# A change to a kernel

A Trainium2 kernel in raw Bass. Each change is traced through the code before it is run; then its result is given, and at the end why.

## The kernel

This version passes the check below. Parts that the changes do not touch are left out, as marked.

~~~python
import itertools
import math
from contextlib import ExitStack
import numpy as np
import concourse.bass as bass
from concourse import mybir
F32 = mybir.dt.float32
BF16 = mybir.dt.bfloat16
I16 = mybir.dt.int16
I32 = mybir.dt.int32
ALU = mybir.AluOpType
ACT = mybir.ActivationFunctionType
AX = mybir.AxisListType
P = 128
N, E = 12500, 412500
DIM, H, D = 64, 4, 8
DH, VD = H * D, DIM // H
ATTR = 18
NB = math.ceil(N / P)
NN = NB * P
CT = 4
CE = CT * P
NU = 8
NS = 4
NCH = math.ceil(E / (CE * NU)) * NU
EP = NCH * CE
NT = NCH * CT
KV = DH + DIM
REC = KV + H
K0, V0 = H, H + DH
ROW = 104
WP = 101
WG = NCH // WP
# ... lines 34 to 36 left out
BIG = 2.0 ** 100
SUM = 4
RB = 4
QB = 8
# ... lines 41 to 72 stand in the diff
               q_rpe_w, q_rpe_b, v_rpe_w, v_rpe_b, out):
    id_dram = nc.dram_tensor("id_dram", (NCH, 3, CE), I16, kind="Internal").ap()
    kv_dram = nc.dram_tensor("kv_dram", (NN, KV), F32, kind="Internal").ap()
    rec_dram = nc.dram_tensor("rec_dram", (RROWS, ROW), F32, kind="Internal").ap()
    qx_dram = nc.dram_tensor("qx_dram", (NN, QX), F32, kind="Internal").ap()
    with ExitStack() as keep:
        def kept(name, shape, dt=F32):
            return keep.enter_context(nc.sbuf_tensor(name, shape, dt))
        T = dict(
            iota_row=kept("iota_row", [P, P], BF16),
            iota_f=kept("iota_f", [P, P]),
            iota_p=kept("iota_p", [P, 1]),
            ident=kept("ident", [P, P]),
            later=kept("later", [P, P]),
# ... lines 87 to 92 stand in the diff
            crowded=kept("crowded", [1, 1], I32),
            outside=kept("outside", [P, 1]),
            more=kept("more", [1, NB], I32),
            win_row=kept("win_row", [1, NCH], I32),
            flag=kept("flag", [1, 1], I32),
        )
        T["qx"] = kept("qx", [P, NB, QX])
        T["qx_ring"] = [T["qx"][:, k, :] for k in range(QB)]
        first = max(SLOTS[t] for t in RANK_OF[::RB])
        T["rec_0"] = T["qx"][:, QB:NB, :].rearrange("p b f -> p (b f)")[:, 0:first * ROW].rearrange("p (s f) -> p s f", f=ROW)
        T["qx_in"] = [keep.enter_context(nc.semaphore(f"qx_in{k}")) for k in range(QB)]
        T["rec_in_0"] = keep.enter_context(nc.semaphore("rec_in0"))
        digits = keep.enter_context(ExitStack())
        T["lo_f"] = digits.enter_context(nc.sbuf_tensor("lo_f", [P, NT], F32))
        T["hi_f"] = digits.enter_context(nc.sbuf_tensor("hi_f", [P, NT], F32))
        T["src_f"] = digits.enter_context(nc.sbuf_tensor("src_f", [P, NT], F32))
# ... lines 109 to 113 left out
def tables_stage(nc, T, xT, src_lin, src_tiles, dst_lin, dst_tiles, qkv_w, qkv_b, k_rpe_w, k_rpe_b,
                 q_rpe_w, q_rpe_b, v_rpe_w, v_rpe_b, id_dram, kv_dram, rec_dram):
    iota_row, iota_f, iota_p, ident, later = (T[k] for k in ("iota_row", "iota_f", "iota_p", "ident", "later"))
    lo_f, hi_f, src_f, qx, room = (T[k] for k in ("lo_f", "hi_f", "src_f", "qx", "room"))
    base, deg, w_attr, win_row, outside = (T[k] for k in ("base", "deg", "w_attr", "win_row", "outside"))
    GT, NG = 64, 4
    GROUPS = -(-NT // GT)
    ROW_TILES = WG * CT
    COLS = ROW_TILES * NEAR
# ... lines 123 to 126 left out
    with ExitStack() as ctx:
        def sb(name, shape, dt=F32):
            return ctx.enter_context(nc.sbuf_tensor(name, shape, dt))
        def sem(name):
            return ctx.enter_context(nc.semaphore(name))
# ... lines 132 to 159 left out
        incl = sb("incl", [P, NB])
# ... lines 161 to 166 left out
        tail = sb("tail", [P, ROW])
        ps_count = ctx.enter_context(nc.psum_tensor("ps_count", [P, 512], F32))
        ps_hist = ctx.enter_context(nc.psum_tensor("ps_hist", [P, 512], F32))
        ps_row = ctx.enter_context(nc.psum_tensor("ps_row", [P, 512], F32))
        ps_x = [ctx.enter_context(nc.psum_tensor(f"ps_x{i}", [P, 8, P], F32)) for i in range(2)]
# ... lines 172 to 175 left out
        w_zero, consts, pool_consts, room_set = (sem(n) for n in ("w_zero", "consts", "pool_consts", "room_set"))
        steps, near_made, near_done = sem("steps"), sem("near_made"), sem("near_done")
# ... lines 178 to 190 left out
        def _(sp):
# ... lines 192 to 223 left out
            for g in range(NXG):
# ... lines 225 to 234 left out
                if g == 9:
                    sp.wait_ge(ids_made, WG + 2)
# ... lines 237 to 243 left out
        def _(pool):
            pool.iota(iota_i[:, :], pattern=[[1, P]], base=0, channel_multiplier=0).then_inc(pool_consts, 1)
            pool.iota(iota_pi[:, :], pattern=[[0, 1]], base=0, channel_multiplier=1).then_inc(pool_consts, 1)
# ... lines 247 to 250 left out
            pool.memset(ident[:, :], 0.0).then_inc(pool_consts, 1)
            pool.memset(later[:, :], 1.0).then_inc(pool_consts, 1)
            pool.wait_ge(pool_consts, 6)
            pool.affine_select(out=ident[:, :], in_=ident[:, :], compare_op=ALU.not_equal, fill=1.0,
                               base=0, pattern=[[-1, P]], channel_multiplier=1).then_inc(pool_consts, 1)
# ... lines 256 to 261 stand in the diff
            pool.wait_ge(org_in, 16)
            pool.tensor_single_scalar(win_row[:, :], origin[0:1, :].rearrange("p (u j) -> p u j", j=CT)[:, :, 0],
                                      float(NN - WIN), ALU.min).then_inc(wins_made, 1)
            pool.wait_ge(src_in, 16)
            pool.tensor_copy(src_f[:, :], src_i[:, :]).then_inc(src_wide, 1)
# ... lines 267 to 273 stand in the diff
            def step(ins):
                nonlocal n
                n += 1
                ins.then_inc(steps, 1)
                dve.wait_ge(steps, n)
            def window_check():
                by_unit = lambda rows: rows[:, :].rearrange("p (g j) -> p g j", j=CT)
                per_unit = minus_win[:, :].unsqueeze(2).broadcast_to((WP, WG, CT))
# ... lines 282 to 308 left out
            for g in range(GROUPS):
                tiles = min(GT, NT - GT * g)
# ... lines 311 to 369 left out
        def _(pe):
            done = 0
            def node_tiles(n):
                nonlocal done
                for b in range(done, min(done + n, NB)):
# ... lines 375 to 379 left out
                    last = nc.tensor.matmul(ps_x[i][:, b % XG, :], xt[i][:, b % XG * P:(b % XG + 1) * P], w_qkv[:, :],
# ... lines 381 to 388 left out
            for q in range(WP):
# ... lines 390 to 392 left out
                last = nc.tensor.matmul(ps_count[0:WP, 0:COLS], pick_row[:, P - 1 - q:P - 1 - q + WP],
# ... lines 394 to 398 left out
            for g in range(LGROUPS):
                pe.wait_ge(hot_made, g + 1)
                for k in range(LG):
                    c = LG * g + k
                    last = nc.tensor.matmul(ps_hist[:, 0:NB], lo_hots[g % 2][:, k // 2, :, k % 2], hi_counts[g % 2][:, k // 2, :, k % 2],
# ... lines 404 to 412 left out
        def _(act):
            def tables(g):
# ... lines 415 to 419 left out
                act.activation(qx[:, XG * g:XG * (g + 1), 0:DH], ps_x[i][:, 0:XG, 0:DH], ACT.Copy,
                               scale=float(D) ** -0.5).then_inc(x_read, 1)
# ... lines 422 to 440 left out
            for g in range(8, NXG):
                tables(g)
            act.wait_ge(narrowed, 2)
# ... lines 444 to 450 stand in the diff
            return ctx.enter_context(nc.sbuf_tensor(name, shape, dt))
        def sem(name):
            return ctx.enter_context(nc.semaphore(name))
        dst_i = sb("dst_i", [P, NT], I32)
        ids_b = [sb(f"ids_b{c}", [P, 3, CE], I16) for c in range(NU)]
        edge_in = [sb(f"edge_in{c}", [P, CE]) for c in range(NU)]
        w_in = [sb(f"w_in{c}", [P, FEAT]) for c in range(NU)]
        kvg = [sb(f"kvg{c}", [P, CT, KV]) for c in range(NS)]
        dst_x = [sb(f"dst_x{c}", [P, CT], I32) for c in range(NU)]
        lo_hotT = [sb(f"lo_hotT{c}", [P, CE]) for c in range(NS)]
        lo_hot = [sb(f"lo_hot{c}", [P, CT, P], BF16) for c in range(NU)]
# ... lines 462 to 476 stand in the diff
        most = sb("most", [NB, 1])
        more_i = sb("more_i", [NB, 1], I32)
        minus_p = sb("minus_p", [P, 1])
        ident_b = sb("ident_b", [P, P], BF16)
        ones_b = sb("ones_b", [P, P], BF16)
        number_b = sb("number_b", [P, P], BF16)
        later_b = sb("later_b", [P, P], BF16)
        one = sb("one", [P, 1])
        rank = [sb(f"rank{c}", [P, CT]) for c in range(NU)]
        first = [sb(f"first{c}", [P, CT]) for c in range(NU)]
        place_i = [sb(f"place_i{c}", [P, CT], I32) for c in range(NU)]
        recs = [sb(f"recs{c}", [P, CT, REC + DH]) for c in range(NU)]
        qk = [sb(f"qk{i}", [P, CT, DH]) for i in range(NS)]
        def pb(name, shape):
            return ctx.enter_context(nc.psum_tensor(name, shape, F32))
# ... lines 492 to 498 stand in the diff
        deg_up, more_steps, more_made, more_out, last_in = (sem(n) for n in ("deg_up", "more_steps", "more_made", "more_out", "last_in"))
        loaded = [sem(f"loaded{c}") for c in range(NU)]
        lo_hotT_made, dst_hotT_made, hots_made, ranked = sem("lo_hotT_made"), sem("dst_hotT_made"), sem("hots_made"), sem("ranked")
# ... lines 502 to 505 left out
        counted, table_ready, looked, placed = sem("counted"), sem("table_ready"), sem("looked"), sem("placed")
        scattered = [sem(f"scattered{c}") for c in range(NU)]
        room_steps = sem("room_steps")
# ... lines 509 to 514 stand in the diff
        LOADED = {False: 0, True: 16 * 3 * (NCH // NU)}
        PARTS = 7
# ... lines 517 to 527 stand in the diff
                step(u, u % NU, u // NU)
        def starts(u, n):
            return isinstance(u, int) and u < n
        def ends(u, n):
            return isinstance(u, int) and u >= NCH - n
        def slot(j, turn, back):
            return (j - back) % NU, turn + (j - back) // NU
        def x_part_in(sp, k):
            b0, b1 = PART * k, PART * (k + 1)
            sp.dma_start(qx[:, b0:b1, DH:DH + DIM], x[P * b0:P * b1, :].rearrange("(b p) f -> p b f", p=P)).then_inc(x_rows, 16)
        def rows_part_out(sp, k):
            b0, b1 = PART * k, PART * (k + 1)
            sp.dma_start(qx_dram[P * b0:P * b1, :].rearrange("(b p) f -> p b f", p=P), qx[:, b0:b1, :]).then_inc(qx_out, 16)
        def load_loop(sp, general):
            z = UNITS[general]
            if general:
                sp.dma_start(dst_i[:, :], dst_tiles).then_inc(dst_in, 16)
            def step(u, j, turn):
                if starts(u, NU) and not general:
                    sp.wait_ge(slots_set[j], 2)
                else:
                    sp.wait_ge(ranked, z + u - NU + 1)
                    sp.wait_ge(feats, z + u - NU + 1)
                at_u = bass.ds(u, 1)
                sp.dma_start(edge_in[j][WIN:WIN + ATTR, :].rearrange("a (j e) -> a j e", j=CT),
                             attr[at_u, :, :].rearrange("u (j a) e -> a (u j) e", j=CT)).then_inc(loaded[j], 16)
                sp.dma_start(ids_b[j][:, :, :], id_dram[at_u, :, :].partition_broadcast(P).rearrange("p a k e -> p (a k) e")).then_inc(loaded[j], 16)
                if not general:
                    w = sp.value_load(win_row[0:1, at_u], min_val=0, max_val=NN - WIN)
                    sp.dma_start(w_in[j][0:WIN, 0:KV], kv_dram[bass.ds(w, WIN), :]).then_inc(loaded[j], 16)
                    if starts(u, NU + PARTS) and u >= NU:
                        x_part_in(sp, u - NU)
                    if ends(u, PARTS):
                        if u == NCH - PARTS:
                            sp.wait_ge(x_rows, 16 * PARTS)
                            sp.wait_ge(based, 1)
                        rows_part_out(sp, u - (NCH - PARTS))
            steps(sp, step)
        def send_loop(pool, general):
# ... lines 567 to 582 left out
            def step(u, j, turn):
                if general:
                    if not starts(u, NS):
                        pool.wait_ge(feats, z + u - NS + 1)
                    gather(u, j, turn)
                if not starts(u, LAG):
                    send(u - LAG, slot(j, turn, LAG)[0])
# ... lines 590 to 593 left out
        def vector_loop(dve, general):
            z = UNITS[general]
            def at_dst(u, j):
                if general:
                    dve.tensor_copy(dst_x[j][:, :], dst_i[:, bass.ds(u * CT, CT)]).then_inc(dst_hotT_made, 1)
            def hots(u, j):
                tiles = bass.ds(u * CT, CT)
                dve.tensor_tensor(lo_hot[j][:, :, :], lo_f[:, tiles].unsqueeze(2).broadcast_to((P, CT, P)),
                                  ps_const[:, 0:1, :].broadcast_to((P, CT, P)), ALU.is_equal)
# ... lines 603 to 615 stand in the diff
            def pick(u, j, m):
# ... lines 617 to 623 stand in the diff
            def place(u, j):
                dve.wait_ge(kv_copied, z + u + 1)
                dve.wait_ge(placed, z + u + 1)
                dve.wait_ge(ranked, z + u + 1)
                dve.scalar_tensor_tensor(place_i[j][:, :], first[j][:, :], float(EP + P), rank[j][:, :], ALU.min, ALU.add).then_inc(filled, 1)
                dve.tensor_tensor(qk[j % NS][:, :, :], recs[j][:, :, REC:REC + DH], recs[j][:, :, K0:V0], ALU.mult).then_inc(dotted, 1)
            def total(u, j):
                dve.wait_ge(dotted, z + u + 1)
                dve.tensor_reduce(recs[j][:, :, 0:H], qk[j % NS][:, :, :].rearrange("p j (h d) -> p j h d", h=H),
                                  AX.X, ALU.add).then_inc(totalled, 1)
            def picks(u, j):
                for m in range(CT):
                    pick(u, j, m)
# ... lines 637 to 655 stand in the diff
                prepare(1, 1)
                at = lambda u: u % NU
                for u in range(HEAD - 4):
                    picks(u, at(u))
                    place(u, at(u))
                    total(u, at(u))
                    ranks(u + 1, at(u + 1), (u + 1) // NU)
# ... lines 663 to 667 left out
                for v in (u + 2, u + 3):
                    ranks(v, at(v), v // NU)
                    prepare(v, at(v))
                total(u, at(u))
                picks(u + 1, at(u + 1))
                for v in (u + 4, u + 5):
                    ranks(v, at(v), v // NU)
                    prepare(v, at(v))
                place(u + 1, at(u + 1))
# ... lines 677 to 688 stand in the diff
                    last = nc.tensor.matmul(ps_cnt[:, 0:NB], lo_hot[j][:, m, :], hi_hot[j][:, m, :], start=False, stop=False,
# ... lines 690 to 701 stand in the diff
                if general:
                    pe.wait_ge(kv_got[j], 16 * CT * turn + 16 * CT)
                else:
                    pe.wait_ge(dst_hotT_made, u + 1)
                if not starts(u, 2):
                    pe.wait_ge(kv_copied, z + u - 1)
                for m in range(CT):
                    tile = slice(P * m, P * (m + 1))
                    if general:
                        nc.tensor.matmul(ps_feat[j % 2][:, m, :], edge_in[j][WIN:K_ROWS, tile], w_in[j][WIN:K_ROWS, :],
                                         start=True, stop=False)
                        last = nc.tensor.matmul(ps_feat[j % 2][:, m, 0:KV], ident[:, :], kvg[j % NS][:, m, :], start=False, stop=True)
                    else:
# ... lines 715 to 721 stand in the diff
                act.wait_ge(feats, z + u + 1)
                if general or not starts(u, NU):
                    act.wait_ge(scattered[j], (16 * sent[j] if general else 0) + 16 * CT * turn)
                act.activation(recs[j][:, :, K0:REC + DH], ps_feat[j % 2][:, :, :], ACT.Copy).then_inc(kv_copied, 1)
            def offsets(u, j, turn):
                act.wait_ge(loaded[j], LOADED[general] + LOADS[general] * turn + LOADS[general])
                if not starts(u, NS):
                    act.wait_ge(looked, z + u - NS + 1)
                act.activation(lo_hotT[j % NS][:, :], ids_b[j][:, 0, :], ACT.Abs, bias=minus_p[:, 0:1]).then_inc(lo_off, 1)
                if not general:
                    act.activation(edge_in[j][0:WIN, :], ids_b[j][0:WIN, 2, :], ACT.Abs, bias=minus_p[0:WIN, 0:1]).then_inc(dst_off, 1)
            def turned(u, j):
                act.wait_ge(lo_off, z + u + 1)
                act.activation(lo_hotT[j % NS][:, :], lo_hotT[j % NS][:, :], ACT.Relu, scale=-1.0, bias=one[:, 0:1]).then_inc(lo_hotT_made, 1)
# ... lines 736 to 739 left out
            def step(u, j, turn):
                ahead, ahead_turn = slot(j, turn, -2)
                soon = starts(u, 3)
                if not ends(u, 2) and not soon:
                    offsets(u + 2, ahead, ahead_turn)
                act.wait_ge(counted, z + u + 1)
                act.activation(free_rec[(j + 1) % 2][:, :], ps_cnt[:, 0:NB], ACT.Copy).then_inc(table_ready, 1)
                if soon:
                    records(u, j, turn)
                    offsets(u + 2, ahead, ahead_turn)
                if not ends(u, 2):
                    turned(u + 2, ahead)
                if not starts(u, 4):
                    before, before_turn = slot(j, turn, 1)
                    records(u - 1, before, before_turn)
            for u in range(2):
                offsets(u, u, 0)
# ... lines 757 to 788 stand in the diff
                nonlocal n
                n += 1
                ins.then_inc(room_steps, 1)
                dve.wait_ge(room_steps, n)
            step(dve.tensor_tensor(beyond[:, :], ranked_deg[:, :], room[:, :], ALU.is_gt))
            step(dve.reduce_max(any_beyond[:, :], beyond[:, :], AX.X))
            dve.sem_inc(beyond_made, 1)
# ... lines 796 to 798 left out
        def in_doubt(eng, again):
            eng.wait_ge(wrong_made, 2)
# ... lines 801 to 803 left out
        def passes_by_tile(dve, turn):
            dve.wait_ge(deg_up, turn + 1)
            dve.reduce_max(most[:, :], ps_look[1][0:NB, 0, :], AX.X).then_inc(more_steps, 1)
            dve.wait_ge(more_steps, 3 * turn + 1)
# ... lines 808 to 820 left out
        def compare(dve):
            n = 0
            def step(ins):
                nonlocal n
                n += 1
                ins.then_inc(wrong_steps, 1)
                dve.wait_ge(wrong_steps, n)
# ... lines 828 to 835 left out
            dve.sem_inc(wrong_made, 1)
# ... lines 837 to 839 left out
        def again_vector(dve):
            n = 8
            def step(ins):
                nonlocal n
                n += 1
                ins.then_inc(wrong_steps, 1)
                dve.wait_ge(wrong_steps, n)
            step(dve.tensor_copy(deg[:, :], true_deg[:, :]))
            step(dve.memset(beyond[:, :], 1.0))
            step(dve.tensor_tensor_scan(incl[:, :], beyond[:, :], deg[:, :], 0.0, ALU.mult, ALU.add))
            step(dve.tensor_tensor(column[:, :], incl[:, :], deg[:, :], ALU.subtract))
            dve.sem_inc(true_sums, 1)
            dve.wait_ge(true_rows, 1)
            step(dve.tensor_copy(real[:, :], ps_look[0][:, 0, 0:1]))
            dve.tensor_scalar(base[:, :], column[:, :], real[:, 0:1], None, ALU.add).then_inc(true_based, 1)
# ... lines 855 to 867 stand in the diff
            act.activation(free_rec[0][:, :], base[:, :], ACT.Copy).then_inc(table_ready, 1)
            act.wait_ge(qx_out, 16 * PARTS)
            act.activation(qx[:, :, QX - 1:QX].bitcast(I32).rearrange("p b a -> p (b a)"), base[:, :], ACT.Copy).then_inc(based, 1)
# ... lines 871 to 879 left out
        def again_pool(pool):
# ... lines 881 to 883 left out
            for j in range(NU):
                pool.wait_ge(scattered[j], 16 * sent[j] + 16 * CT * (NCH // NU))
# ... lines 886 to 895 left out
        def _(pool):
# ... lines 897 to 912 left out
            pool.wait_ge(T["qx_in"][0], 16)
            pool.indirect_dma_start(T["rec_0"][:, 0:SLOTS[RANK_OF[0]], :].rearrange("p s f -> p (s f)"), None, rec_dram[:, :],
                                    bass.IndirectOffsetOnAxis(T["qx_ring"][0][:, QX - 1:QX].bitcast(I32), 0)).then_inc(T["rec_in_0"], 16)
        @block.vector
        def _(dve):
            dve.memset(edge_in[0][WIN:WIN + 32, :], 1.0).then_inc(slots_set[0], 1)
            dve.tensor_copy(w_in[0][:, :], w_attr[:, :]).then_inc(slots_set[0], 1)
            dve.tensor_scalar(minus_p[:, :], iota_p[:, :], -1.0, None, ALU.mult).then_inc(biases, 1)
            dve.memset(one[:, :], 1.0).then_inc(biases, 1)
            dve.tensor_copy(ident_b[:, :], ident[:, :]).then_inc(const_in, 1)
            dve.memset(ones_b[:, :], 1.0).then_inc(const_in, 1)
            dve.tensor_copy(number_b[:, :], iota_p[:, :].broadcast_to((P, P))).then_inc(const_in, 1)
            dve.tensor_copy(later_b[:, :], later[:, :]).then_inc(const_in, 1)
            dve.wait_ge(consts_up, 1)
            passes_by_tile(dve, 0)
            vector_loop(dve, False)
            compare(dve)
            in_doubt(dve, again_vector)
# ... lines 931 to 942 stand in the diff
                             stop=True).then_inc(wrong_summed, 1)
            in_doubt(pe, again_tensor)
            pe.wait_ge(beyond_made, 1)
            nc.tensor.matmul(ps_look[0][0:1, 0, 0:1], any_beyond[:, 0:1], one_col[:, 0:1], start=True,
                             stop=True).then_inc(beyond_summed, 1)
        @block.scalar
        def _(act):
            act.activation(free_rec[0][:, :], base[:, :], ACT.Copy).then_inc(table_ready, 1)
            act.activation(qx[:, :, QX - 1:QX].bitcast(I32).rearrange("p b a -> p (b a)"), base[:, :], ACT.Copy).then_inc(based, 1)
# ... lines 952 to 954 left out
def attend_stage(nc, T, rec_dram, qx_dram, out):
    iota_row, iota_p, iota_f, ident, base, deg, more = (T[k] for k in ("iota_row", "iota_p", "iota_f", "ident", "base", "deg", "more"))
    ranked_deg, node_i, crowded = (T[k] for k in ("ranked", "node_i", "crowded"))
    with ExitStack() as ctx:
        def sb(name, shape, dt=F32):
            return ctx.enter_context(nc.sbuf_tensor(name, shape, dt))
        def sem(name):
            return ctx.enter_context(nc.semaphore(name))
        def pb(name, shape):
            return ctx.enter_context(nc.psum_tensor(name, shape, F32))
# ... lines 965 to 970 left out
        qx, rec_0, rec_in_0, qx_in = T["qx_ring"], T["rec_0"], T["rec_in_0"], T["qx_in"]
# ... lines 972 to 1052 left out
        def overflow(eng, loop, after=None, before=None):
# ... lines 1054 to 1076 left out
        def _(pool):
# ... lines 1078 to 1108 left out
            def send(b):
                rows = rows_of(b)
# ... lines 1111 to 1133 left out
        def _(pe):
# ... lines 1135 to 1148 left out
            for b in range(NB):
# ... lines 1150 to 1156 left out
                for k in range(0, s, SUM):
                    n = min(SUM, s - k)
                    last = nc.tensor.matmul(ps_sum[i][:, 0:n, :], ident[:, :], msg[i][:, k:k + n, :], start=(k == 0),
# ... lines 1160 to 1162 left out
        def _(dve):
            def chained(sem_of, kept):
                def step(ins):
                    kept[0] += 1
                    ins.then_inc(sem_of, 1)
                    dve.wait_ge(sem_of, kept[1] + kept[0])
# ... lines 1169 to 1250 left out
            def scale(b):
# ... lines 1252 to 1315 left out
        def _(act):
            def exps(p, logits, negated, totals):
                for h in range(H):
                    last = act.activation(p[:, h, :], logits[:, h, :], ACT.Exp, bias=negated[:, h:h + 1],
                                          accum_out=totals[:, h:h + 1])
# ... lines 1321 to 1349 left out
            def statistics(b):
# ... lines 1351 to 1354 left out
                act.activation(spread_out[:, 1, :], row, ACT.Square, bias=minus_mean[:, b:b + 1],
                               accum_out=spread[:, b:b + 1]).then_inc(squared, 1)
# ... lines 1357 to 1424 left out
~~~

## The check

Each version is built for the chip and then run in the instruction-level simulator with its race detector on. The run must end, and the outputs must be finite and agree with the reference within bounds. A version can fail by a data race, a semaphore race, a deadlock, NaN or inf, wrong values, a read of memory that it has not written, or a refusal by the build. The simulator fills memory that was never written with NaN and refuses most reads of bytes that still belong to an earlier tile.

## Change 1, to the kernel above

~~~diff
--- before.py
+++ after.py
@@ -41,32 +41,34 @@
 YB = 42
 SX = 128
 XG = 7
-def slots_by_rank(rows, per_row, mean, risk):
+def slots_by_rank(nodes, per_tile, tiles, mean, risk):
     tail, term, s = [1.0], math.exp(-mean), 0
     while tail[-1] > 1e-15:
         tail.append(max(tail[-1] - term, 0.0))
         s += 1
         term *= mean / s
+    def more_than(k, q):
+        ways = lambda i: math.lgamma(nodes + 1) - math.lgamma(i + 1) - math.lgamma(nodes - i + 1)
+        return sum(math.exp(ways(i) + i * math.log(q) + (nodes - i) * math.log1p(-q)) for i in range(k + 1, min(nodes, k + 3000) + 1))
     slots = []
-    for t in range(per_row):
-        n = 0
-        while True:
-            q = tail[n + 1] if n + 1 < len(tail) else 0.0
-            if rows * sum(math.comb(per_row, k) * q ** k * (1 - q) ** (per_row - k) for k in range(t + 1, per_row + 1)) < risk:
-                break
+    for t in range(tiles):
+        k, n = per_tile * t, 0
+        while n + 1 < len(tail) and tail[n + 1] > 0.0 and (nodes * tail[n + 1] > k + 1 or more_than(k, tail[n + 1]) >= risk):
             n += 1
         slots.append(max(n, 12))
     return slots
-SLOTS = slots_by_rank(P, NB, E / N, 1e-3)
+SLOTS = slots_by_rank(N, P, NB, E / N, 1e-3)
 SMAX, SMIN = max(SLOTS), min(SLOTS)
 RROWS = EP + P + CE
 REAL_TILES = -(-E // P)
 QX = DH + DIM + 1
 NEAR = 7
-KEYS = -(-NB // 8) * 8
+COLS_4 = -(-NB // 4) * 4
+LEAST = P - 2
+ID = 2 ** 14
 AHEAD = RB + 2
 RANK_OF = [NB - 1, NB - 2, NB - 3, *range(NB - 3)]
-assert SMAX + SX + P <= CE and WP * WG == NCH and NCH % NU == 0 and NB % (2 * XG) == 0 and NT % 32 == 0
+assert NN <= ID and SMAX < LEAST and SMAX + SX + P <= CE and WP * WG == NCH and NCH % NU == 0 and NB % (2 * XG) == 0 and NT % 32 == 0
 def row_of(v):
     return v.rearrange("(a n) -> a n", a=1)
 def gnn_kernel(nc, x, xT, src_lin, src_tiles, dst_lin, dst_tiles, attr, qkv_w, qkv_b, k_rpe_w, k_rpe_b,
@@ -87,6 +89,7 @@
             base=kept("base", [P, NB]),
             deg=kept("deg", [P, NB]),
             w_attr=kept("w_attr", [P, FEAT]),
+            nothing=kept("nothing", [P, P], BF16),
             room=kept("room", [P, NB]),
             ranked=kept("ranked_deg", [P, NB]),
             node_i=kept("node_i", [P, NB], I32),
@@ -256,6 +259,7 @@
             pool.affine_select(out=later[:, :], in_=later[:, :], compare_op=ALU.is_gt, fill=0.0,
                                base=0, pattern=[[1, P]], channel_multiplier=-1).then_inc(pool_consts, 1)
             pool.memset(tail[:, :], 0.0).then_inc(tail_zero, 1)
+            pool.memset(T["nothing"][:, :], 0.0).then_inc(room_set, 1)
             changes = [t for t in range(NB) if t == 0 or SLOTS[t] != SLOTS[t - 1]]
             for t0, t1 in zip(changes, changes[1:] + [NB]):
                 pool.memset(room[:, t0:t1], float(SLOTS[t0] + 1)).then_inc(room_set, 1)
@@ -267,7 +271,7 @@
             pool.wait_ge(src_wide, 1)
             pool.wait_ge(wins_made, 1)
             pool.wait_ge(pool_consts, 8)
-            pool.wait_ge(room_set, len(changes))
+            pool.wait_ge(room_set, len(changes) + 1)
         @block.vector
         def _(dve):
             n = 0
@@ -444,7 +448,7 @@
 def sort_stage(nc, T, x, attr, dst_tiles, id_dram, kv_dram, rec_dram, qx_dram):
     iota_p, ident, later = (T[k] for k in ("iota_p", "ident", "later"))
     lo_f, hi_f, src_f, base, w_attr, win_row, flag = (T[k] for k in ("lo_f", "hi_f", "src_f", "base", "w_attr", "win_row", "flag"))
-    deg, more, iota_f, qx = (T[k] for k in ("deg", "more", "iota_f", "qx"))
+    deg, more, iota_f, iota_row, qx = (T[k] for k in ("deg", "more", "iota_f", "iota_row", "qx"))
     room, ranked_deg, node_i, crowded, outside = (T[k] for k in ("room", "ranked", "node_i", "crowded", "outside"))
     with ExitStack() as ctx:
         def sb(name, shape, dt=F32):
@@ -462,15 +466,24 @@
         hi_hot = [sb(f"hi_hot{c}", [P, CT, NB], BF16) for c in range(NU)]
         free_rec = [sb(f"free_rec{i}", [P, NB]) for i in range(2)]
         picked = [sb(f"picked{c}", [P, CT, NB]) for c in range(NS)]
-        matches = [sb(f"matches{c}", [P, CT * (CT + 1) // 2 * P], BF16) for c in range(NS)]
+        matches = [sb(f"matches{c}", [P, CT * (CT + 1) // 2 * P], BF16) for c in range(2)]
         more_dram = nc.dram_tensor("more_dram", (NB,), I32, kind="Internal").ap()
-        by_deg = [dst_i[:, 128 * k:128 * k + KEYS] for k in range(7)]
-        keys = [v[:, 0:NB].bitcast(F32) for v in by_deg[0:2]]
-        in_order = by_deg[2].bitcast(F32)
-        column, beyond = (v[:, 0:NB].bitcast(F32) for v in by_deg[3:5])
-        order_i, high_i = (v[:, 0:NB] for v in by_deg[5:7])
+        PER_TURN = 4
+        PASS_TURNS = COLS_4 // PER_TURN
+        beyond = dst_i[:, 0:NB].bitcast(F32)
+        column = dst_i[:, 128:128 + NB].bitcast(F32)
+        packed, nth_col, tile_col = (sb(n, [P, COLS_4]) for n in ("packed", "nth_col", "tile_col"))
+        before_key, spot = (sb(n, [P, COLS_4 + 1]) for n in ("before_key", "spot"))
+        keys = before_key[:, 1:COLS_4 + 1]
+        four_spots = sb("four_spots", [P, PER_TURN])
+        spot_i, digit_i = (sb(n, [P, COLS_4], I32) for n in ("spot_i", "digit_i"))
+        key_hot = [sb(f"key_hot{i}", [P, P], BF16) for i in range(2)]
+        nth_hot = [sb(f"nth_hot{i}", [P, P]) for i in range(2)]
+        tile_hot = [sb(f"tile_hot{i}", [P, NB]) for i in range(2)]
+        by_key, key_junk = nth_hot
+        rest_b = sb("rest_b", [P, P], BF16)
         real = sb("real", [P, 1])
-        true_deg, incl = (dst_i[:, 128 * k:128 * k + NB].bitcast(F32) for k in (7, 8))
+        true_deg, incl = (dst_i[:, 128 * k:128 * k + NB].bitcast(F32) for k in (2, 3))
         any_wrong = sb("any_wrong", [P, 1])
         any_beyond = sb("any_beyond", [P, 1])
         one_col = sb("one_col", [P, 1])
@@ -492,7 +505,10 @@
         ps_const = ctx.enter_context(nc.psum_tensor("ps_const", [P, 8, P], BF16))
         ps_cnt = pb("ps_cnt", [P, 512])
         ps_feat = [pb(f"ps_feat{i}", [P, CT, FEAT]) for i in range(2)]
-        ps_look = [pb(f"ps_look{c}", [P, CT, P]) for c in range(NS)]
+        ps_look = [pb(f"ps_look{c}", [P, CT, P]) for c in range(2)]
+        ps_rank = pb("ps_rank", [P, 512])
+        ps_key = ps_rank[:, 0:P]
+        ps_order = ps_rank[:, P:P + NB]
         slots_set, dst_in = [sem(f"slot_set{c}") for c in range(NU)], sem("sort_dst_in")
         biases = sem("biases")
         const_in, consts_up = sem("const_in"), sem("consts_up")
@@ -509,6 +525,8 @@
         order_steps, beyond_made, beyond_summed, based, x_rows, qx_out = (
             sem(n) for n in ("order_steps", "beyond_made", "beyond_summed", "based", "x_rows", "qx_out"))
         units_sent = sem("units_sent")
+        key_hots, key_sums, found, spots_kept, spot_hots, spot_sums = (
+            sem(n) for n in ("key_hots", "key_sums", "found", "spots_kept", "spot_hots", "spot_sums"))
         wrong_steps, wrong_made, wrong_summed = sem("wrong_steps"), sem("wrong_made"), sem("wrong_summed")
         true_sums, true_rows, true_based = sem("true_sums"), sem("true_rows"), sem("true_based")
         LOADS = {False: 16 * 3, True: 16 * 2}
@@ -517,11 +535,33 @@
         PART = NB // PARTS
         sent = [sum(u * CT + m < REAL_TILES for u in range(c, NCH, NU) for m in range(CT)) for c in range(NU)]
         UNITS = {False: 0, True: NCH}
+        RANKED = 10 + 3 + 5 + 4
         HEAD = 2 * NU
+        BOTH = 2 * COLS_4 + 2
+        ONCE = COLS_4 + 2
         def steps(eng, step, head=True):
             for u in range(HEAD if head else 0):
                 step(u, u % NU, u // NU)
             with eng.Fori(HEAD // NU, NCH // NU - 1) as it:
+                for j in range(NU):
+                    step(NU * it + j, j, it)
+            for u in range(NCH - NU, NCH):
+                step(u, u % NU, u // NU)
+        def steps_with_order(eng, step, one_column, after_pass, at, keep=None):
+            first = HEAD // NU
+            for k in range(3):
+                with eng.Fori(first, first + PASS_TURNS) as it:
+                    for j in range(NU):
+                        of_turn, q = PER_TURN * it - PER_TURN * first, j // 2
+                        column_of_order = None
+                        if j % 2 == at:
+                            column_of_order = lambda: one_column[k](of_turn + q, q % 2, q)
+                        elif keep and k == 1 and j == NU - 1:
+                            column_of_order = lambda: keep(of_turn)
+                        step(NU * it + j, j, it, column_of_order)
+                after_pass[k]()
+                first += PASS_TURNS
+            with eng.Fori(first, NCH // NU - 1) as it:
                 for j in range(NU):
                     step(NU * it + j, j, it)
             for u in range(NCH - NU, NCH):
@@ -603,13 +643,13 @@
                 dve.tensor_tensor(hi_hot[j][:, :, :], hi_f[:, tiles].unsqueeze(2).broadcast_to((P, CT, NB)),
                                   ps_const[:, 0:1, 0:NB].broadcast_to((P, CT, NB)), ALU.is_equal).then_inc(hots_made, 1)
             def ranks(u, j, turn):
-                if general or not starts(u, NS):
-                    dve.wait_ge(ranked, z + u - NS + 1)
+                if general or not starts(u, 2):
+                    dve.wait_ge(ranked, z + u - 1)
                 dve.wait_ge(loaded[j], LOADED[general] + LOADS[general] * turn + LOADS[general])
                 for m in range(CT):
                     before, junk = P * (m + 1), P * (m * (m + 1) // 2)
                     last = dve.scalar_tensor_tensor(
-                        matches[j % NS][:, junk:junk + before], ids_b[j][:, 1, 0:before], src_f[:, bass.ds(u * CT + m, 1)],
+                        matches[j % 2][:, junk:junk + before], ids_b[j][:, 1, 0:before], src_f[:, bass.ds(u * CT + m, 1)],
                         ps_const[:, CT - m:CT + 1, :].rearrange("p a e -> p (a e)"),
                         ALU.is_equal, ALU.mult, accum_out=rank[j][:, m:m + 1])
                 last.then_inc(ranked, 1)
@@ -617,7 +657,7 @@
                 if m == 0:
                     dve.wait_ge(looked, z + u + 1)
                 ins = dve.tensor_tensor_reduce(
-                    out=picked[j % NS][:, m, :], in0=hi_hot[j][:, m, :], in1=ps_look[j % NS][:, m, 0:NB], scale=1.0, scalar=0.0,
+                    out=picked[j % NS][:, m, :], in0=hi_hot[j][:, m, :], in1=ps_look[j % 2][:, m, 0:NB], scale=1.0, scalar=0.0,
                     op0=ALU.mult, op1=ALU.add, accum_out=first[j][:, m:m + 1])
                 if m == CT - 1:
                     ins.then_inc(placed, 1)
@@ -637,19 +677,74 @@
             def prepare(u, j):
                 at_dst(u, j)
                 hots(u, j)
-            def step(u, j, turn):
+            def step(u, j, turn, column_of_order=None):
                 at = lambda back: slot(j, turn, back)[0]
                 if not ends(u, -2):
                     picks(u - 2, at(2))
                 total(u - 3, at(3))
                 if not ends(u, 2):
                     ranks(u + 2, *slot(j, turn, -2))
+                if column_of_order:
+                    column_of_order()
                 if not ends(u, -2):
                     place(u - 2, at(2))
                 if not ends(u, 2):
                     prepare(u + 2, at(-2))
-                if not general and isinstance(u, int) and u == NCH - NU:
-                    by_degree(dve, 0)
+            turn_of, chain = int(general), [0]
+            def ordered(ins):
+                chain[0] += 1
+                ins.then_inc(order_steps, 1)
+                dve.wait_ge(order_steps, RANKED * turn_of + chain[0])
+            def make_keys():
+                last = slice(NB - 1, NB)
+                ordered(dve.memset(before_key[:, :], 2.0 * P))
+                ordered(dve.memset(packed[:, :], 0.0))
+                ordered(dve.memset(spot[:, :], 0.0))
+                ordered(dve.tensor_scalar(rest_b[:, :], later_b[:, :], -1.0, 1.0, ALU.mult, ALU.add))
+                ordered(dve.tensor_single_scalar(real[:, :], iota_p[:, :], float(N - (NB - 1) * P), ALU.is_lt))
+                ordered(dve.tensor_scalar(packed[:, 0:NB], iota_f[:, 0:NB], float(P), iota_p[:, 0:1], ALU.mult, ALU.add))
+                ordered(dve.tensor_scalar(keys[:, 0:NB], deg[:, :], float(LEAST), 1.0, ALU.min, ALU.add))
+                ordered(dve.tensor_tensor(keys[:, last], keys[:, last], real[:, :], ALU.mult))
+                ordered(dve.scalar_tensor_tensor(packed[:, 0:NB], keys[:, 0:NB], float(ID), packed[:, 0:NB], ALU.mult, ALU.add))
+                ordered(dve.tensor_scalar(keys[:, 0:NB], keys[:, 0:NB], -1.0, float(P - 1), ALU.mult, ALU.add))
+            def key_of(c, i, q):
+                dve.tensor_scalar(key_hot[i][:, :], ps_const[:, 0, :], keys[:, bass.ds(c, 1)], None, ALU.is_equal).then_inc(key_hots, 1)
+            def count_key(c, i, q):
+                dve.wait_ge(key_sums, BOTH * turn_of + 2 + c - 1)
+                key_of(c, i, q)
+            def firsts_of_keys():
+                dve.wait_ge(key_sums, BOTH * turn_of + 2 + COLS_4)
+                ordered(dve.tensor_copy(key_junk[:, :], ps_key))
+                ordered(dve.tensor_tensor_scan(by_key[:, :], ones_b[:, :], key_junk[:, :], 0.0, ALU.mult, ALU.add))
+                ordered(dve.tensor_tensor(ps_key, by_key[:, :], key_junk[:, :], ALU.subtract))
+            def find_spot(c, i, q):
+                dve.wait_ge(key_sums, BOTH * turn_of + 2 + COLS_4 + c)
+                dve.scalar_tensor_tensor(key_junk[:, :], iota_row[:, :], before_key[:, bass.ds(c, 1)], ps_key, ALU.is_equal, ALU.mult,
+                                         accum_out=four_spots[:, q:q + 1]).then_inc(found, 1)
+                key_of(c, i, q)
+            def keep_spots(c):
+                dve.wait_ge(found, COLS_4 * turn_of + c + PER_TURN)
+                dve.tensor_copy(spot[:, bass.ds(c, PER_TURN)], four_spots[:, :]).then_inc(spots_kept, 1)
+            def split_spots():
+                dve.wait_ge(spots_kept, PASS_TURNS * turn_of + PASS_TURNS)
+                ordered(dve.tensor_copy(spot_i[:, :], spot[:, 1:COLS_4 + 1]))
+                ordered(dve.tensor_single_scalar(digit_i[:, :], spot_i[:, :], 7, ALU.arith_shift_right))
+                ordered(dve.tensor_copy(tile_col[:, :], digit_i[:, :]))
+                ordered(dve.tensor_single_scalar(spot_i[:, :], spot_i[:, :], P - 1, ALU.bitwise_and))
+                ordered(dve.tensor_copy(nth_col[:, :], spot_i[:, :]))
+            def put_in_order(c, i, q):
+                at_c = bass.ds(c, 1)
+                dve.wait_ge(spot_sums, ONCE * turn_of + 2 + c - 1)
+                dve.tensor_scalar(nth_hot[i][:, :], ps_const[:, 0, :], nth_col[:, at_c], None, ALU.is_equal)
+                dve.tensor_scalar(tile_hot[i][:, :], ps_const[:, 0, 0:NB], tile_col[:, at_c], packed[:, at_c], ALU.is_equal,
+                                  ALU.mult).then_inc(spot_hots, 1)
+            def take_order():
+                dve.wait_ge(spot_sums, ONCE * turn_of + 2 + COLS_4)
+                ordered(dve.tensor_copy(spot_i[:, 0:NB], ps_order))
+                ordered(dve.tensor_single_scalar(digit_i[:, 0:NB], spot_i[:, 0:NB], int(math.log2(ID)), ALU.arith_shift_right))
+                ordered(dve.tensor_copy(ranked_deg[:, :], digit_i[:, 0:NB]))
+                ordered(dve.tensor_single_scalar(node_i[:, :], spot_i[:, 0:NB], ID - 1, ALU.bitwise_and))
+                assert chain[0] == RANKED, chain
             def head():
                 prepare(0, 0)
                 ranks(0, 0, 0)
@@ -677,12 +772,26 @@
             if general:
                 dve.wait_ge(dst_in, 16)
             head()
-            steps(dve, step, False)
+            make_keys()
+            steps_with_order(dve, step, (count_key, find_spot, put_in_order), (firsts_of_keys, split_spots, take_order), 0, keep_spots)
             for u in range(NCH, NCH + 3):
                 step(u, u % NU, u // NU)
         def tensor_loop(pe, general):
             z = UNITS[general]
-            def step(u, j, turn):
+            turn_of = int(general)
+            def count_key(c, i, q):
+                pe.wait_ge(key_hots, 2 * COLS_4 * turn_of + c + 1)
+                nc.tensor.matmul(ps_key, ones_b[:, :], key_hot[i][:, :], start=False, stop=False, skip_group_check=True).then_inc(key_sums, 1)
+            def key_before(c, i, q):
+                pe.wait_ge(key_hots, 2 * COLS_4 * turn_of + COLS_4 + c + 1)
+                pe.wait_ge(found, COLS_4 * turn_of + c + 1)
+                nc.tensor.matmul(ps_key, rest_b[:, :], key_hot[1 - i][:, :], start=False, stop=False, skip_group_check=True)
+                nc.tensor.matmul(ps_key, later_b[:, :], key_hot[i][:, :], start=False, stop=False, skip_group_check=True).then_inc(key_sums, 1)
+            def put_in_order(c, i, q):
+                pe.wait_ge(spot_hots, COLS_4 * turn_of + c + 1)
+                nc.tensor.matmul(ps_order, nth_hot[i][:, :], tile_hot[i][:, :], start=False, stop=False,
+                                 skip_group_check=True).then_inc(spot_sums, 1)
+            def step(u, j, turn, column_of_order=None):
                 pe.wait_ge(hots_made, z + u + 1)
                 pe.wait_ge(table_ready, (NCH + 1 if general else 0) + u + 1)
                 for m in range(CT):
@@ -690,12 +799,12 @@
                                             skip_group_check=True)
                 last.then_inc(counted, 1)
                 pe.wait_ge(lo_hotT_made, z + u + 1)
-                if not starts(u, NS):
-                    pe.wait_ge(placed, z + u - NS + 1)
+                if not starts(u, 2):
+                    pe.wait_ge(placed, z + u - 1)
                 elif u == 1:
                     pe.wait_ge(more_steps, 4 if general else 1)
                 for m in range(CT):
-                    last = nc.tensor.matmul(ps_look[j % NS][:, m, 0:NB], lo_hotT[j % NS][:, P * m:P * (m + 1)], free_rec[j % 2][:, :],
+                    last = nc.tensor.matmul(ps_look[j % 2][:, m, 0:NB], lo_hotT[j % NS][:, P * m:P * (m + 1)], free_rec[j % 2][:, :],
                                             start=True, stop=True)
                 last.then_inc(looked, 1)
                 pe.wait_ge(loaded[j], LOADED[general] + LOADS[general] * turn + LOADS[general])
@@ -715,7 +824,11 @@
                         last = nc.tensor.matmul(ps_feat[j % 2][:, m, :], edge_in[j][0:K_ROWS, tile], w_in[j][0:K_ROWS, :],
                                                 start=True, stop=True)
                 last.then_inc(feats, 1)
-            steps(pe, step)
+                if column_of_order:
+                    column_of_order()
+            for u in range(HEAD):
+                step(u, u % NU, u // NU)
+            steps_with_order(pe, step, (count_key, key_before, put_in_order), (lambda: None,) * 3, 1)
         def scalar_loop(act, general):
             z = UNITS[general]
             def records(u, j, turn):
@@ -757,32 +870,6 @@
                 turned(u, u)
             steps(act, step)
             records(NCH - 1, (NCH - 1) % NU, NCH // NU - 1)
-        RANKED = 5 + 2 * (KEYS // 8) - 1 + 6
-        def by_degree(dve, turn):
-            n = RANKED * turn
-            def step(ins):
-                nonlocal n
-                n += 1
-                ins.then_inc(order_steps, 1)
-                dve.wait_ge(order_steps, n)
-            last = slice(NB - 1, NB)
-            step(dve.tensor_single_scalar(real[:, :], iota_p[:, :], float(N - (NB - 1) * P), ALU.is_lt))
-            step(dve.tensor_scalar(column[:, :], deg[:, :], 1.0, 1023.0, ALU.add, ALU.min))
-            step(dve.scalar_tensor_tensor(keys[0][:, :], column[:, :], float(P), iota_f[:, 0:NB], ALU.mult, ALU.add))
-            step(dve.tensor_scalar(keys[0][:, last], keys[0][:, last], -float(NB - 1), real[:, 0:1], ALU.add, ALU.mult))
-            step(dve.tensor_single_scalar(keys[0][:, last], keys[0][:, last], float(NB - 1), ALU.add))
-            for k in range(KEYS // 8):
-                eight = in_order[:, 8 * k:8 * k + 8]
-                step(dve.max(out=eight, in_=keys[k % 2][:, :]))
-                if k < KEYS // 8 - 1:
-                    step(dve.match_replace(out=keys[(k + 1) % 2][:, :], in_to_replace=eight, in_values=keys[k % 2][:, :], imm_value=-1.0))
-            step(dve.tensor_copy(order_i[:, :], in_order[:, 0:NB]))
-            step(dve.tensor_single_scalar(high_i[:, :], order_i[:, :], 7, ALU.arith_shift_right))
-            step(dve.tensor_copy(ranked_deg[:, :], high_i[:, :]))
-            step(dve.tensor_single_scalar(order_i[:, :], order_i[:, :], P - 1, ALU.bitwise_and))
-            step(dve.tensor_copy(column[:, :], order_i[:, :]))
-            step(dve.tensor_scalar(node_i[:, :], column[:, :], float(P), iota_p[:, 0:1], ALU.mult, ALU.add))
-            assert n == RANKED * turn + RANKED
         def within_room(dve):
             n = 0
             def step(ins):
@@ -855,13 +942,21 @@
             passes_by_tile(dve, 1)
             dve.wait_ge(true_based, 1)
             vector_loop(dve, True)
-            by_degree(dve, 1)
+        def open_counts(pe):
+            nc.tensor.matmul(ps_cnt[:, 0:NB], ident[:, :], base[:, :], start=True, stop=False, skip_group_check=True)
+        def open_order(pe):
+            every = iota_row[:, :].unsqueeze(1).broadcast_to((P, 4, P))
+            nc.tensor.matmul(ps_rank[:, :].rearrange("p (a e) -> p a e", a=4), T["nothing"][:, :], every, start=True, stop=False,
+                             skip_group_check=True)
+            pe.sem_inc(key_sums, 2)
+            pe.sem_inc(spot_sums, 2)
         def again_tensor(pe):
             pe.wait_ge(true_sums, 1)
             nc.tensor.matmul(ps_look[0][:, 0, 0:1], later[:, :], incl[:, NB - 1:NB], start=True, stop=True).then_inc(true_rows, 1)
             nc.tensor.transpose(ps_look[1][0:NB, 0, :], deg[:, :], ident[:, :]).then_inc(deg_up, 1)
             pe.wait_ge(true_based, 1)
-            nc.tensor.matmul(ps_cnt[:, 0:NB], ident[:, :], base[:, :], start=True, stop=False, skip_group_check=True)
+            open_counts(pe)
+            open_order(pe)
             tensor_loop(pe, True)
         def again_scalar(act):
             act.wait_ge(true_based, 1)
@@ -931,12 +1026,13 @@
             within_room(dve)
         @block.tensor
         def _(pe):
-            nc.tensor.matmul(ps_cnt[:, 0:NB], ident[:, :], base[:, :], start=True, stop=False, skip_group_check=True)
+            open_counts(pe)
             nc.tensor.transpose(ps_look[1][0:NB, 0, :], deg[:, :], ident[:, :]).then_inc(deg_up, 1)
             pe.wait_ge(const_in, 4)
             for k, turned in enumerate((number_b,) + (ones_b,) * (CT - 1) + (later_b,)):
                 last = nc.tensor.transpose(ps_const[:, k, :], turned[:, :], ident_b[:, :])
             last.then_inc(consts_up, 1)
+            open_order(pe)
             tensor_loop(pe, False)
             pe.wait_ge(wrong_made, 1)
             nc.tensor.matmul(ps_look[0][0:1, 0, 0:1], any_wrong[:, 0:1], one_col[:, 0:1], start=True,
~~~

### Trace

1. The hunks, in order.
 - `slots_by_rank`: a global order over N nodes; new `COLS_4`, `LEAST`, `ID`.
 - `nothing`: kept bf16 [128,128], zeroed by Pool with an increment of `room_set`, whose wait grows by 1.
 - Sort buffers: `matches` goes from 4 to 2; `packed`, `before_key`, `spot`, `key_hot`, `nth_hot`, `tile_hot`, `rest_b` and others are new; the `dst_i` views move.
 - PSUM: `ps_look` goes from 4 to 2; `ps_rank` is new, split into `ps_key` and `ps_order`.
 - Six semaphores; `RANKED`; `steps_with_order`.
 - `ranks`, `pick` and the PE lookup use `% 2`.
 - Vector and tensor loops gain one ordering column every second unit; `by_degree` goes; `open_order` is added.

2. Constants. NB=98, NN=12544, NCH=808, so there are 101 turns. COLS_4=100 and PASS_TURNS=25. HEAD//NU=2, so the passes cover turns 2–26, 27–51 and 52–76, then 77–99, then the last turn. Every unit still runs once. With NN ≤ 16384 and keys ≤ 127, `packed` stays below 127·16384+12544 ≈ 2.1M, under 2^24, so it is exact in fp32.

3. Slots. For t=0 the old and new rules are nearly the same bound, about 70 for mean 33, and `rec_0` holds (90·97)//104 = 83. For t=97, k=12416 and 12500·tail[1] exceeds 12417, so the loop advances; `tail[1]` is just below 1, so `log1p` is safe. The asserts hold.

4. PSUM: const 1, cnt 1, feat 2, look 2, rank 1 make 7 banks of 8.

5. SBUF bytes per partition. Kept constants come to 8160, `qx` 38024 and digits 38784, giving 84968. Then: dst_i 12928, ids_b 24576, edge_in 16384, w_in 4096, kvg 6144, dst_x 128, lo_hotT 8192, lo_hot 8192, hi_hot 6272, free_rec 784, picked 6272, matches 5120. That gives 184056. New buffers add 5400, small ones and bf16 constants about 1440, recs 16896, qk 2048: about 209840. The Trainium skill's SBUF page leaves about 208 KiB = 212992. The spare is about 3 KiB, and net growth is only about 0.5 KiB. It fits, padding of small tensors included.

6. Two lookup banks. PE step u waits `placed >= z + u - 1`, which is unit u-2 picked, the previous user of `ps_look[u % 2]`. DVE step u runs picks(u-2) first, needing only looked(u-2). In the head, picks(u) precedes the preparation of later units, and u=1 still waits for `more_steps`. For `matches`, `ranked >= z + u - 1` covers unit u-2. Both are ordered, with no cycle.

7. Does `make_keys` yield the right keys? Real nodes get 127-(min(deg,126)+1), in 0..126; pads get 127; columns 98 and 99 keep 256 and match nothing. `rest_b` = 1-`later_b`, and `later` is 1 where the free index exceeds the partition. Each instruction is chained by `order_steps`. Counts are 10, 3, 5 and 4, which is RANKED=22, so the assert holds.

8. Pass 1. `open_order` adds 2 to `key_sums`. DVE c=0 waits 1; c=2 waits 3, meaning matmul 0 is done before `key_hot[0]` is overwritten; c=99 waits 100, meaning 0..97 are done. PE waits `key_hots >= c + 1` at the odd unit after. Can `pe.sem_inc` fire before the opening matmul completes? It can, as the Trainium skill's PSUM page says of sequencer increments. However, DVE first touches `ps_rank` at `key_sums >= 102`, which needs all 100 later matmuls, and the same page states that matmuls complete in program order. Nothing relies on the early increment for data.

9. Written bits. The opener writes all 512 columns with `start=True`, from `nothing` (zero) times finite `iota_row`. Every bit is set. The PSUM page says DVE writes leave bits alone, so after `ps_key` is overwritten with exclusive sums, `start=False` matmuls add onto it. `ps_order` remains zero with bits set. No second start clears the bank within a turn. `nothing` is zeroed in the tables stage, whose Pool queue waits for `len(changes) + 1`.

10. Pass 2. find_spot(c) waits 102+c, so key_before 0..c-1 are done; key_before(c) waits `found >= c + 1`. The DVE read and PE write of the bank alternate strictly. At c=0 `before_key` is 256, giving spot 0, and `key_hot[1]` is column 99, all zero. At c=1, `ps_key` holds the starts plus earlier partitions of column 0: the correct spot. At c=99 it covers column 98. `key_hot[c%2]` was last read by key_before(c-1), which is waited for.

11. `four_spots`: `keep_spots` waits `found` of 4, 8, … 100 and copies. The next find_spot writes column 0 with no wait on `spots_kept`. Is this a race? It is a write after a read on VectorE, four other instruction groups later: the copy comes before a `place` that increments `dotted`, and `total` of the next step waits for that count before `find_spot` writes; `total` and a later `place` share `qk` in the same direction. The read-after-write hazard warned of by the skill is closed by the `found` wait. `spot` columns reach 100 of 101.

12. Aliases: `nth_hot` is `by_key` and `key_junk`. `split_spots` waits `spots_kept` 25, which follows found 100, so both are free. Pass 3: c waits 2+c-1, so matmul c-2 is done before its buffer is reused. Two DVE writes precede one increment, on the later of two in-order instructions, as `hots` does. The scalars `tile_col` and `packed` are both fp32, so they share one dtype, as the pointer rule requires.

13. Pass boundaries: could `firsts_of_keys` deadlock? It stands after DVE unit 215 and needs PE unit 215. That needs hots(215) from DVE step 213, placed(213) from step 215 and kv_copied(213) from ACT, which depends on earlier scatters. All precede the wait. Passes 2 and 3 are alike.

14. Order result: spot 12500 onward are the pads, in tile 97 partitions 84–127, where they lay before. Idle columns have `packed`=0 and add nothing. `ranked_deg` is min(deg,126)+1 or 0; `node_i` is the node. Operands: each DVE op has at most one PSUM input, and all start at partition 0.

15. Second turn: key_sums is 202 per turn, spot_sums 102, key_hots 200, found 100, spots_kept 25, matching the offsets. `real` and `deg` are chained before use. The consumers of `node_i` in left-out lines cannot be checked, though the order now finishes earlier.

16. Forecast: no fault was found. The riskiest access is DVE rewriting `ps_key` inside PE's open accumulation, closed by the 102 wait before and the `found` wait after. The version is expected to pass, with residual risk in the tight SBUF total and unseen lines.

Verdict before the run: it passes the check (chance of passing: 80 in 100).

### Result

The version passed the check. It also gave the right result on a Trainium2 chip.

## Why change 1 passed

A near version failed with a data race:

~~~text
PsumBankConflict: PSUM bank conflict (core 0): PE WRITE(ps_cnt) and the earlier Activation READ(ps_cnt) both use PSUM bank 1, partitions 0-31, and nothing orders them: the earlier instruction is Activation instruction #154 and engine PE is only synchronized with Activation instructions through #151.
Prior Instruction I-11712 : ACT Activation wait:S[counted]>=R[Activation_tmp_11709] out=[dt.float32@free_rec0_set:[[98, 128], [1, 98]]] in=[dt.float32@ps_cnt_set:[[512, 128], [1, 98]], 0, 1, 0] func=ActivationFunctionType.Copy  update:S[table_ready]++1
[cut]
~~~

From that version to this one (the hunks that bear on the fault; 10 others are left out):

~~~diff
--- before.py
+++ after.py
@@ -501,8 +505,9 @@
         ps_const = ctx.enter_context(nc.psum_tensor("ps_const", [P, 8, P], BF16))
         ps_cnt = pb("ps_cnt", [P, 512])
-        ps_key = ps_cnt[:, P:2 * P]
-        ps_order = ps_cnt[:, 2 * P:2 * P + NB]
         ps_feat = [pb(f"ps_feat{i}", [P, CT, FEAT]) for i in range(2)]
-        ps_look = [pb(f"ps_look{c}", [P, CT, P]) for c in range(NS)]
+        ps_look = [pb(f"ps_look{c}", [P, CT, P]) for c in range(2)]
+        ps_rank = pb("ps_rank", [P, 512])
+        ps_key = ps_rank[:, 0:P]
+        ps_order = ps_rank[:, P:P + NB]
         slots_set, dst_in = [sem(f"slot_set{c}") for c in range(NU)], sem("sort_dst_in")
         biases = sem("biases")
@@ -648,5 +658,5 @@
                     dve.wait_ge(looked, z + u + 1)
                 ins = dve.tensor_tensor_reduce(
-                    out=picked[j % NS][:, m, :], in0=hi_hot[j][:, m, :], in1=ps_look[j % NS][:, m, 0:NB], scale=1.0, scalar=0.0,
+                    out=picked[j % NS][:, m, :], in0=hi_hot[j][:, m, :], in1=ps_look[j % 2][:, m, 0:NB], scale=1.0, scalar=0.0,
                     op0=ALU.mult, op1=ALU.add, accum_out=first[j][:, m:m + 1])
                 if m == CT - 1:
@@ -787,10 +800,10 @@
                 last.then_inc(counted, 1)
                 pe.wait_ge(lo_hotT_made, z + u + 1)
-                if not starts(u, NS):
-                    pe.wait_ge(placed, z + u - NS + 1)
+                if not starts(u, 2):
+                    pe.wait_ge(placed, z + u - 1)
                 elif u == 1:
                     pe.wait_ge(more_steps, 4 if general else 1)
                 for m in range(CT):
-                    last = nc.tensor.matmul(ps_look[j % NS][:, m, 0:NB], lo_hotT[j % NS][:, P * m:P * (m + 1)], free_rec[j % 2][:, :],
+                    last = nc.tensor.matmul(ps_look[j % 2][:, m, 0:NB], lo_hotT[j % NS][:, P * m:P * (m + 1)], free_rec[j % 2][:, :],
                                             start=True, stop=True)
                 last.then_inc(looked, 1)
@@ -931,8 +944,9 @@
             vector_loop(dve, True)
         def open_counts(pe):
+            nc.tensor.matmul(ps_cnt[:, 0:NB], ident[:, :], base[:, :], start=True, stop=False, skip_group_check=True)
+        def open_order(pe):
             every = iota_row[:, :].unsqueeze(1).broadcast_to((P, 4, P))
-            nc.tensor.matmul(ps_cnt[:, :].rearrange("p (a e) -> p a e", a=4), T["nothing"][:, :], every, start=True, stop=False,
+            nc.tensor.matmul(ps_rank[:, :].rearrange("p (a e) -> p a e", a=4), T["nothing"][:, :], every, start=True, stop=False,
                              skip_group_check=True)
-            nc.tensor.matmul(ps_cnt[:, 0:NB], ident[:, :], base[:, :], start=False, stop=False, skip_group_check=True)
             pe.sem_inc(key_sums, 2)
             pe.sem_inc(spot_sums, 2)
@@ -943,4 +957,5 @@
             pe.wait_ge(true_based, 1)
             open_counts(pe)
+            open_order(pe)
             tensor_loop(pe, True)
         def again_scalar(act):
@@ -1018,4 +1033,5 @@
                 last = nc.tensor.transpose(ps_const[:, k, :], turned[:, :], ident_b[:, :])
             last.then_inc(consts_up, 1)
+            open_order(pe)
             tensor_loop(pe, False)
             pe.wait_ge(wrong_made, 1)
~~~

The easiest place to break is the PSUM bank that the ordering columns use. ACT copies the counts out of `ps_cnt` in every unit: `act.wait_ge(counted, z + u + 1)`, then `free_rec` from `ps_cnt[:, 0:NB]`, then `table_ready`. PE waits for that copy only at the head of the next unit.

The near version cut `ps_key` and `ps_order` out of `ps_cnt`. `column_of_order` runs at the end of PE's step, after `counted` of the same unit, so its matmul meets ACT's read in one bank at other columns. The message shows this: a PE write and an Activation read of `ps_cnt`, bank 1, with PE synchronized only through #151 while the read is #154. The PE instruction is not named; it is likely the ordering matmul of the first pass. The rule is the skill's PSUM page: two engines on one bank and quadrant must be ordered, whatever the columns.

Here `ps_rank = pb("ps_rank", [P, 512])` is a separate tensor, opened by `open_order`, and ACT has no printed read of it. PE and DVE alternate there through `key_sums`, `key_hots` and `found`. The bank comes from `ps_look`, cut from four to two, which `if not starts(u, 2): pe.wait_ge(placed, z + u - 1)` keeps safe.

The trace in hindsight. The forecast was right. Steps 6, 8 and 10 decided it: the two-deep lookup waits, the 102 wait before DVE touches `ps_rank`, and the `found` wait between DVE's read and PE's write. Two details were wrong without changing the result. Step 6 says that in the head `picks(u)` precedes the preparation of later units, but `prepare(1, 1)` stands before the first `picks`; the PE waits, not that order, keep the lookup banks safe. Step 11 counts four instruction groups between `keep_spots` and the next `find_spot`, but place, prepare, picks, total and ranks make five. The trace never said why the ordering sums need a bank apart from `ps_cnt`, which ACT reads each unit; step 4 only counted banks. Steps 4 and 5 rested on the left-out value of `FEAT` and unseen tensors, step 6 partly on left-out head lines, and step 15 left `node_i`'s readers open. The pass settles the space, the build and those readers for this input; the chip run also gave the right result.

To carry over. When matmuls are added to a PSUM bank and quadrant that another engine reads every iteration, check that the new write is ordered after that read, since disjoint columns do not help; a wait at the head of the next iteration comes too late for a write at the tail of this one.
